# A change to a kernel

A Trainium2 kernel in Tile for eight cores. Each change is traced through the code before it is run; then its result is given, and at the end why.

## The inputs

From the reference program:

~~~python
kernel_name = 'mk_seq_postln_d1_jaxref_r8_450cb3'
_drawn_inputs = setup_float32
def setup_float32(seed: int=0):
    np.random.seed(seed)
    _w = jnp.asarray
    def _L0_attn_setup():
        import jax, jax.numpy as jnp
        import numpy as np
        import math
        EMBED_DIM = 128
        NUM_HEADS = 16
        HEAD_DIM = EMBED_DIM // NUM_HEADS
        key = jax.random.key(0)
        ks = jax.random.split(key, 5)
        B, S, D = (2, 256, EMBED_DIM)
        s = 1.0 / math.sqrt(D)
        x = jax.random.normal(ks[0], (B, S, D), dtype=jnp.float32)
        W_qkv = jax.random.normal(ks[1], (3 * D, D), dtype=jnp.float32) * s
        b_qkv = jax.random.normal(ks[2], (3 * D,), dtype=jnp.float32) * 0.01
        W_out = jax.random.normal(ks[3], (D, D), dtype=jnp.float32) * s
        b_out = jax.random.normal(ks[4], (D,), dtype=jnp.float32) * 0.01
        return {'x': x, 'W_qkv': W_qkv, 'b_qkv': b_qkv, 'W_out': W_out, 'b_out': b_out}
    _L0_attn_in = _L0_attn_setup()
    def _L0_ffn_setup():
        import jax, jax.numpy as jnp
        import numpy as np
        TOP_K = 8
        key = jax.random.key(0)
        ks = jax.random.split(key, 6)
        B, S, D, F, E = (2, 128, 128, 64, 64)
        x = jax.random.normal(ks[0], (B, S, D), dtype=jnp.float32)
        centroids = jax.random.normal(ks[1], (E, D), dtype=jnp.float32) * 0.05
        expert_biases = jnp.zeros((E,), dtype=jnp.float32)
        Ws_up = jax.random.normal(ks[2], (D, F), dtype=jnp.float32) / np.sqrt(D)
        Ws_down = jax.random.normal(ks[3], (F, D), dtype=jnp.float32) / np.sqrt(F)
        W_up = jax.random.normal(ks[4], (E, D, F), dtype=jnp.float32) / np.sqrt(D)
        W_down = jax.random.normal(ks[5], (E, F, D), dtype=jnp.float32) / np.sqrt(F)
        return {'x': x, 'centroids': centroids, 'expert_biases': expert_biases, 'Ws_up': Ws_up, 'Ws_down': Ws_down, 'W_up': W_up, 'W_down': W_down}
    _L0_ffn_in = _L0_ffn_setup()
    _d = {'L0_attn_x': _L0_attn_in['x'], 'L0_attn_W_qkv': _L0_attn_in['W_qkv'], 'L0_attn_b_qkv': _L0_attn_in['b_qkv'], 'L0_attn_W_out': _L0_attn_in['W_out'], 'L0_attn_b_out': _L0_attn_in['b_out'], 'L0_ffn_centroids': _L0_ffn_in['centroids'], 'L0_ffn_expert_biases': _L0_ffn_in['expert_biases'], 'L0_ffn_Ws_up': _L0_ffn_in['Ws_up'], 'L0_ffn_Ws_down': _L0_ffn_in['Ws_down'], 'L0_ffn_W_up': _L0_ffn_in['W_up'], 'L0_ffn_W_down': _L0_ffn_in['W_down']}
    _x0 = _d['L0_attn_x']
    _d['L0_attn_x'] = jax.random.normal(jax.random.fold_in(jax.random.key(0), 1), (4, 1024, 128), dtype=_x0.dtype)
    del _x0
    return _d
def setup_float32(seed=0):
    import zlib
    import numpy as np
    out = dict(_drawn_inputs(seed))
    spreads = {'L0_ffn_expert_biases': (0.0, 0.1)}
    factors = {}
    for name, (base, spread) in spreads.items():
        noise = np.random.default_rng([zlib.crc32(name.encode()), seed]).standard_normal(out[name].shape)
        drawn = base * np.exp(spread * noise) if base else spread * noise
        out[name] = jnp.asarray(drawn.astype(out[name].dtype))
    for name, factor in factors.items():
        out[name] = (out[name] * factor).astype(out[name].dtype)
    return out
def setup_inputs():
    return {k: jnp.asarray(v).astype(jnp.bfloat16) for k, v in setup_float32(0).items()}
~~~

## The kernel

This version passes the check below.

~~~python
from itertools import chain
import numpy as np
import ml_dtypes
import concourse.bass as bass
import concourse.tile as tile
from concourse import mybir
from concourse.masks import make_identity
BF = mybir.dt.bfloat16
F32 = mybir.dt.float32
ACTF = mybir.ActivationFunctionType
ALU = mybir.AluOpType
AX = mybir.AxisListType
ET = mybir.EngineType
S = 1024
H = 16
E = 64
NQ = 512
GROUPS = [(0, 256), (256, 128), (384, 128)]
NA = 384
DIST = [1e9] * H
KD = 12
KF = 25
DIAG_SHIFT = 48.0
RT8 = float(np.sqrt(8.0))
def input_shard_spec():
    return {"L0_attn_x": (("core_a", "core_b"), None, None)}
def _bf(a):
    return np.asarray(a, dtype=np.float32).astype(ml_dtypes.bfloat16)
def _tables():
    slopes = 2.0 ** (-0.5 * np.arange(H))
    ct = np.zeros((128, 3, 4), np.float32)
    tabs = np.zeros((128, S + NQ), np.float32)
    u = np.arange(S)
    halves = (((u // 128) * 128).astype(np.float32), (u % 128).astype(np.float32))
    k = np.arange(128)
    d = np.abs(k[:, None] - k[None, :])
    mask = np.zeros((128, H, 128), np.float32)
    for h in range(H):
        t, g = divmod(h, 4)
        b = 32 * g
        v = slopes[h] * np.sqrt(8.0)
        shift = float(_bf(v * DIAG_SHIFT))
        mask[:, h, :] = np.exp(shift / np.sqrt(8.0) - slopes[h] * d)
        pieces = []
        for _ in range(3):
            p = float(_bf(v))
            pieces.append(p)
            v -= p
        ct[b + 8:b + 11, 0, t] = 1.0
        ct[b + 11, 0, t] = shift
        ct[b + 24, 0, t] = shift
        for w, sg in ((1, 1.0), (2, -1.0)):
            ct[b + 11, w, t] = -1.0
            ct[b + 24, w, t] = 1.0
        for i, p in enumerate(pieces):
            for j in range(2):
                ct[b + 18 + 2 * i + j, 0, t] = p
                tabs[b + 12 + 2 * i + j, :S] = halves[j]
                tabs[b + 18 + 2 * i + j, S:] = -halves[j][:NQ]
                for w, sg in ((1, 1.0), (2, -1.0)):
                    ct[b + 12 + 2 * i + j, w, t] = sg * p
    pt = np.zeros((8, 128, 256), np.float32)
    for core in range(8):
        if core % 2 == 0:
            pt[core, :, :128] = np.eye(128)
        else:
            pt[core, :, 128:] = np.eye(128)[:, ::-1]
    return ct, _bf(tabs), _bf(mask), _bf(pt)
def _segments(q0, q1, hp):
    segs = []
    dist = max(DIST[hp], DIST[hp + 1])
    for kb in range(8):
        a = max(q0, int(max(-1e6, 128 * kb - dist)))
        b = min(q1, int(min(1e6, 128 * kb + 128 + dist)))
        if a >= b:
            continue
        cuts = sorted({a, b} | {x for x in (128 * kb, 128 * kb + 128) if a < x < b})
        for p, q in zip(cuts, cuts[1:]):
            kind = "m" if q <= 128 * kb else ("p" if p >= 128 * kb + 128 else "d")
            segs.append((kb, p, q, kind))
    return segs
def _units(segs, width=512):
    units, cur, used = [], [], 0
    for kb, a, b, kind in segs:
        while a < b:
            n = min(width - used, b - a)
            if n > 0:
                cur.append((kb, a, a + n, kind, used))
                used += n
                a += n
            if used == width:
                units.append((cur, used))
                cur, used = [], 0
    if cur:
        units.append((cur, used))
    return units
def kernel(tc, ins, outs):
    nc = tc.nc
    ct_np, tabs_np, mask_np, pt_np = _tables()
    ct_d = nc.inline_tensor(ct_np, name="ct_tab")
    tabs_d = nc.inline_tensor(tabs_np, name="tabs_tab")
    mask_d = nc.inline_tensor(mask_np.reshape(128, H * 128), name="mask_tab")
    pt_d = nc.inline_tensor(pt_np, name="pt_tab")
    x = ins["L0_attn_x"]
    out = outs[0]
    pid = nc.sync.partition_id()
    cw_d = nc.dram_tensor("cw_scratch", [2, 32, NA], BF)
    with (
        tc.sbuf_pool(name="const", bufs=1) as cst,
        tc.sbuf_pool(name="work", bufs=2) as wk,
        tc.psum_pool(name="psS", bufs=3) as psS,
        tc.psum_pool(name="psO", bufs=1) as psO,
        tc.psum_pool(name="psM", bufs=1) as psM,
    ):
        def st(shape, dt, name):
            return cst.tile(shape, dt, name=name)
        xs = st([128, 8, 128], BF, "xs")
        pt = st([128, 256], BF, "pt")
        wq = st([128, 3, 128], BF, "wq")
        idb = st([128, 128], BF, "idb")
        ctab = st([128, 3, 4], F32, "ctab")
        tabs = st([128, S + NQ], BF, "tabs")
        bcol = st([128, 2], BF, "bcol")
        idpad = st([128, 4, 128], BF, "idpad")
        mask = st([128, H, 128], BF, "mask")
        wo = st([128, 128], BF, "wo")
        bvc = st([128, 1], BF, "bvc")
        boutb = st([128, 128], BF, "boutb")
        cen = st([64, 128], BF, "cen")
        ebias = st([128, E], BF, "ebias")
        wsu = st([128, 64], BF, "wsu")
        wsd = st([64, 128], BF, "wsd")
        wu = st([128, E, 64], BF, "wu")
        wd = st([128, 32, 128], BF, "wd")
        bq = ins["L0_attn_b_qkv"]
        make_identity(nc, idb[:])
        nc.scalar.dma_start(out=wq[:], in_=ins["L0_attn_W_qkv"].rearrange("(a p) d -> p a d", p=128))
        nc.scalar.dma_start(out=xs[:, 0:4, :], in_=x[0, 0:512].rearrange("(b p) d -> p b d", p=128))
        nc.sync.dma_start(out=pt[:], in_=pt_d[bass.ds(pid, 1)].rearrange("o p f -> (o p) f"))
        nc.scalar.dma_start(out=xs[:, 4:8, :], in_=x[0, 512:1024].rearrange("(b p) d -> p b d", p=128))
        nc.sync.dma_start(out=bcol[:], in_=bq[0:256].rearrange("(a c) -> c a", a=2))
        nc.scalar.dma_start(out=ctab[:], in_=ct_d[:, :, :])
        nc.sync.dma_start(out=tabs[:], in_=tabs_d[:, :])
        nc.sync.dma_start(out=mask[:], in_=mask_d[:, :].rearrange("p (h q) -> p h q", h=H))
        nc.sync.dma_start(out=wo[:], in_=ins["L0_attn_W_out"][:, :])
        nc.sync.dma_start(out=bvc[:], in_=bq[256:384].rearrange("(d o) -> d o", o=1))
        nc.sync.dma_start(out=boutb[:], in_=ins["L0_attn_b_out"].rearrange("(o d) -> o d", o=1).partition_broadcast(128))
        nc.sync.dma_start(out=cen[:], in_=ins["L0_ffn_centroids"][:, :])
        nc.sync.dma_start(
            out=ebias[:], in_=ins["L0_ffn_expert_biases"].rearrange("(o e) -> o e", o=1).partition_broadcast(128)
        )
        nc.sync.dma_start(out=wsu[:], in_=ins["L0_ffn_Ws_up"][:, :])
        nc.sync.dma_start(out=wsd[:], in_=ins["L0_ffn_Ws_down"][:, :])
        nc.sync.dma_start(out=wu[:], in_=ins["L0_ffn_W_up"].rearrange("e d f -> d e f"))
        nc.sync.dma_start(out=wd[:], in_=ins["L0_ffn_W_down"].rearrange("(i two) f d -> (two f) i d", two=2))
        wpad = st([128, 2, 4, 128], BF, "wpad")
        nc.vector.memset(wpad[:], 0.0)
        nc.vector.memset(idpad[:], 0.0)
        nc.vector.tensor_copy(
            idpad[:].rearrange("p t (g m) -> p (t g) m", m=32)[:, :, 0:8], idb[:].rearrange("p (h m) -> p h m", m=8)
        )
        vaug = st([128, 8, H, 32], BF, "vaug")
        nc.gpsimd.memset(vaug[:, 0:4], 1.0)
        nc.gpsimd.memset(vaug[:, 4:8], 1.0)
        nhalf = st([128, 4], F32, "nhalf")
        nc.gpsimd.memset(nhalf[:], -0.5)
        warm = st([1, 8], F32, "warm")
        nc.vector.memset(warm[:], 0.0)
        idf = st([128, 128], F32, "idf")
        pf = st([128, 128], F32, "pf")
        cvec = st([128, 3, 4], F32, "cvec")
        xT = st([128, S], BF, "xT")
        qT = st([128, 2, 4, NQ], BF, "qT")
        kT = st([128, 4, S], BF, "kT")
        wvo = st([128, 2, 128], BF, "wvo")
        x1 = st([128, 4, 128], F32, "x1")
        x1T = st([128, NQ], F32, "x1T")
        x1b = st([128, NQ], BF, "x1b")
        cwT = st([64, NQ], BF, "cwT")
        res = st([128, 4, 128], BF, "res")
        sel = st([64, E, 64], BF, "sel")
        cenT = st([128, 64], F32, "cenT")
        biasb = st([128, 128], F32, "biasb")
        cwb = st([128, 32, NA], BF, "cwb")
        osb = [st([128, 4, n], F32, f"osb{g}") for g, (_, n) in enumerate(GROUPS)]
        def s_tile(name):
            return psS.tile([128, 2, 512], F32, name=name, tag="S")
        sus = []
        for g, (c0, n) in enumerate(GROUPS):
            for t in range(4):
                ua = _units(_segments(c0, c0 + n, 4 * t))
                ub = _units(_segments(c0, c0 + n, 4 * t + 2))
                m = max(len(ua), len(ub))
                for i in range(m):
                    sus.append((g, t, [u[i] if i < len(u) else None for u in (ua, ub)], i == 0, i == m - 1))
        first = {}
        lastu = {}
        for i, (g, t, us, _, _) in enumerate(sus):
            for hh in range(2):
                if us[hh] is not None:
                    lastu[(g, t, hh)] = i
        def scores(i):
            g, t, us, _, _ = sus[i]
            tiles = []
            work = [[], []]
            for hh in range(2):
                if us[hh] is None:
                    tiles.append(None)
                    continue
                sp = s_tile("sp")
                tiles.append(sp)
                for kb, a, b, kind, off in us[hh][0]:
                    for e in range(2):
                        work[hh].append((sp[:, e, off:off + b - a], 32 * (2 * hh + e), kb, a, b, kind))
            for j in range(0, max(len(w) for w in work), 2):
                for hh in range(2):
                    for o, r0, kb, a, b, kind in work[hh][j:j + 2]:
                        kk = KD if kind == "d" else KF
                        nc.tensor.matmul(
                            o, lhsT=kT[r0:r0 + kk, t, kb * 128:(kb + 1) * 128],
                            rhs=qT[r0:r0 + kk, 1 if kind == "m" else 0, t, a:b],
                            start=True, stop=True,
                        )
            return tiles
        def exps(i, tiles):
            g, t, us, _, _ = sus[i]
            ps = []
            for hh in range(2):
                if us[hh] is None:
                    ps.append(None)
                    continue
                unit, used = us[hh]
                p = wk.tile([128, 2, 512], BF, name="p", tag="p", bufs=6)
                nc.scalar.activation(p[:, :, 0:used], tiles[hh][:, :, 0:used], ACTF.Exp, scale=float(1.0 / RT8))
                ps.append(p)
            return ps
        def masks(i, ps):
            g, t, us, _, _ = sus[i]
            for hh in range(2):
                if us[hh] is None:
                    continue
                hp = 4 * t + 2 * hh
                p = ps[hh]
                for kb, a, b, kind, off in us[hh][0]:
                    if kind == "d":
                        m0 = a - 128 * kb
                        nc.vector.tensor_mul(
                            p[:, :, off:off + b - a], p[:, :, off:off + b - a], mask[:, hp:hp + 2, m0:m0 + b - a]
                        )
        oacc = {}
        def pvs(i, ps):
            g, t, us, fst, lst = sus[i]
            c0, n = GROUPS[g]
            if fst:
                oacc[0] = psO.tile([128, n], F32, name="o", tag="O")
            o = oacc[0]
            work = [[], []]
            for hh in range(2):
                if us[hh] is None:
                    continue
                merged = []
                for kb, a, b, kind, off in us[hh][0]:
                    if merged and merged[-1][0] == kb and merged[-1][2] == a:
                        merged[-1][2] = b
                    else:
                        merged.append([kb, a, b, off])
                for mi, (kb, a, b, off) in enumerate(merged):
                    last = lastu[(g, t, hh)] == i and mi == len(merged) - 1
                    for e in range(2):
                        work[hh].append((kb, a, b, off, 2 * hh + e, e, last))
            for j in range(0, max(len(w) for w in work), 2):
                for hh in range(2):
                    for kb, a, b, off, gi, e, last in work[hh][j:j + 2]:
                        key = (g, t, gi)
                        nc.tensor.matmul(
                            o[32 * gi:32 * gi + 32, a - c0:b - c0],
                            lhsT=vaug[:, kb, 4 * t + gi, :], rhs=ps[hh][:, e, off:off + b - a],
                            start=key not in first, stop=last, skip_group_check=True,
                            tile_position=(0, 32 * gi),
                        )
                        first[key] = True
            if lst:
                nc.vector.tensor_copy(osb[g][:, t, :], o[:])
        with tc.manual_schedule(engines={ET.PE, ET.Activation, ET.DVE}):
            nc.scalar.activation(warm[:], warm[:], ACTF.Exp)
            wT = psM.tile([128, 3, 128], BF, name="wT", tag="M")
            for a in range(3):
                nc.tensor.transpose(wT[:, a, :], wq[:, a, :], idb[:])
            for a in range(2):
                nc.vector.tensor_copy(
                    wpad[:, a].rearrange("p t (g m) -> p (t g) m", m=32)[:, :, 0:8],
                    wT[:, a, :].rearrange("p (h m) -> p h m", m=8),
                )
            nc.scalar.copy(wvo[:, 0, :], wT[:, 2, :])
            xps = []
            for half in range(2):
                xp = s_tile("xp")[:, 0, :]
                xps.append(xp)
                for j in range(4):
                    b = half * 4 + j
                    o = xp[:, j * 128:(j + 1) * 128]
                    nc.tensor.matmul(o, lhsT=xs[:, b, :], rhs=pt[:, 0:128], start=True, stop=False)
                    nc.tensor.matmul(o, lhsT=xs[:, 7 - b, :], rhs=pt[:, 128:256], start=False, stop=True)
                if half == 0:
                    nc.vector.tensor_copy(xT[:, 0:256], xps[0][:, 0:256])
                    nc.vector.tensor_copy(xT[:, 256:512], xps[0][:, 256:512])
                    bp = psO.tile([128, 4, 2], F32, name="bp", tag="O")
                    for t in range(4):
                        nc.tensor.matmul(bp[:, t, :], lhsT=idpad[:, t, :], rhs=bcol[:], start=True, stop=True)
                    for w, a in ((0, 1), (1, 0), (2, 0)):
                        nc.vector.tensor_add(cvec[:, w, :], ctab[:, w, :], bp[:, :, a])
                    k0 = s_tile("k0")
                    for c in (0, 256):
                        nc.tensor.matmul(k0[:, 0, c:c + 256], lhsT=wpad[:, 1, 0, :], rhs=xT[:, c:c + 256], start=True, stop=True)
                        nc.tensor.matmul(k0[:, 1, c:c + 256], lhsT=wpad[:, 0, 0, :], rhs=xT[:, c:c + 256], start=True, stop=True)
            nc.scalar.copy(xT[:, 512:1024], xps[1])
            def evac_k(t, ps, c0, a, b):
                nc.vector.scalar_tensor_tensor(
                    kT[:, t, c0 + a:c0 + b], ps[:, a:b], cvec[:, 0, t:t + 1], tabs[:, c0 + a:c0 + b], op0=ALU.add, op1=ALU.add
                )
            def proj_k(t, c0, ps):
                nc.tensor.matmul(ps, lhsT=wpad[:, 1, t, :], rhs=xT[:, c0:c0 + 512], start=True, stop=True)
                evac_k(t, ps, c0, 0, 512)
            def evac_q(t, ps, w, a, b):
                nc.vector.scalar_tensor_tensor(
                    qT[:, w, t, a:b], ps[:, a:b], cvec[:, 1 + w, t:t + 1], tabs[:, S + a:S + b],
                    op0=ALU.add, op1=ALU.add if w == 0 else ALU.subtract,
                )
            def proj_v(half, ps):
                for j in range(4):
                    kb = half * 4 + j
                    nc.tensor.matmul(
                        ps[:, j * 128:(j + 1) * 128], lhsT=xT[:, kb * 128:(kb + 1) * 128], rhs=wvo[:, 0, :], start=True, stop=True
                    )
                nc.vector.tensor_copy(
                    vaug[:, half * 4:half * 4 + 4, :, 0:8], ps.rearrange("p (b h m) -> p b h m", b=4, m=8)
                )
            q0 = k0[:, 1, :]
            evac_k(0, k0[:, 0, :], 0, 0, 256)
            for w in range(2):
                evac_q(0, q0, w, 0, 256)
            tiles = scores(0)
            evac_k(0, k0[:, 0, :], 0, 256, 512)
            m1 = psM.tile([128, 512], F32, name="m1", tag="M")
            proj_v(0, m1[:])
            for w in range(2):
                evac_q(0, q0, w, 256, 512)
            def fill_setup():
                ps = psM.tile([128, 512], F32, name="f", tag="M")
                proj_k(0, 512, ps[:])
                yield
                ps = psM.tile([128, 512], F32, name="f", tag="M")
                proj_v(1, ps[:])
                yield
                for t in range(1, 4):
                    ps = psM.tile([128, 512], F32, name="f", tag="M")
                    proj_k(t, 0, ps[:])
                    yield
                    ps = psM.tile([128, 512], F32, name="f", tag="M")
                    nc.tensor.matmul(ps[:], lhsT=wpad[:, 0, t, :], rhs=xT[:, 0:512], start=True, stop=True)
                    for w in range(2):
                        evac_q(t, ps[:], w, 0, 512)
                    yield
                    ps = psM.tile([128, 512], F32, name="f", tag="M")
                    proj_k(t, 512, ps[:])
                    yield
                nc.vector.tensor_copy(idf[:], idb[:])
                nc.vector.tensor_add(pf[:], pt[:, 0:128], pt[:, 128:256])
                nc.gpsimd.tensor_copy(sel[:], idb[0:64, 0:64].unsqueeze(2).broadcast_to([64, E, 64]))
                ps = psM.tile([128, 128], BF, name="f", tag="M")
                nc.tensor.transpose(ps[:], wo[:], idb[:])
                nc.vector.tensor_copy(wvo[:, 1, :], ps[:])
                bvr = wk.tile([128, 128], BF, name="bvr", tag="bvr")
                nc.vector.tensor_copy(bvr[:], bvc[:].broadcast_to([128, 128]))
                yield
                ps = psM.tile([128, 128], F32, name="f", tag="M")
                nc.tensor.matmul(ps[:], lhsT=bvr[:], rhs=wvo[:, 1, :], start=True, stop=True)
                nc.vector.tensor_add(biasb[:], ps[:], boutb[:])
                yield
                ps = psM.tile([128, 64], BF, name="f", tag="M")
                nc.tensor.transpose(ps[:], cen[:], idb[0:64, 0:64])
                nc.vector.tensor_copy(cenT[:], ps[:])
                yield
            def fill_post(g):
                c0, n = GROUPS[g]
                nt = n // 128
                j0 = c0 // 128
                ats = []
                for j in range(nt):
                    ot = psM.tile([128, 4, 128], F32, name="ot", tag="M")
                    for t in range(4):
                        nc.tensor.transpose(ot[:, t, :], osb[g][:, t, j * 128:(j + 1) * 128], idf[:])
                    ov = ot[:].rearrange("p t (g m) -> p (t g) m", m=32)
                    rden = wk.tile([128, H, 1], F32, name="rden", tag="rden")
                    nc.vector.reciprocal(rden[:], ov[:, :, 8:9])
                    at = wk.tile([128, H, 8], BF, name="at", tag="at")
                    nc.vector.tensor_mul(at[:], ov[:, :, 0:8], rden[:].broadcast_to([128, H, 8]))
                    ats.append(at)
                    yield
                aT = psM.tile([128, nt, 128], BF, name="aT", tag="M")
                for j in range(nt):
                    nc.tensor.transpose(aT[:, j, :], ats[j][:].rearrange("p h m -> p (h m)"), idb[:])
                attT = wk.tile([128, nt, 128], BF, name="attT", tag="attT")
                nc.vector.tensor_copy(attT[:], aT[:])
                yield
                z = psM.tile([128, nt, 128], F32, name="z", tag="M")
                for j in range(nt):
                    jj = j0 + j
                    nc.tensor.matmul(z[:, j, :], lhsT=pt[:, 0:128], rhs=xs[:, jj, :], start=True, stop=False)
                    nc.tensor.matmul(z[:, j, :], lhsT=pt[:, 128:256], rhs=xs[:, 7 - jj, :], start=False, stop=False)
                    nc.tensor.matmul(z[:, j, :], lhsT=attT[:, j, :], rhs=wvo[:, 1, :], start=False, stop=True)
                zsb = wk.tile([128, nt, 128], F32, name="zsb", tag="zsb")
                nc.vector.tensor_add(zsb[:], z[:], biasb[:].unsqueeze(1).broadcast_to([128, nt, 128]))
                yield
                stats = wk.tile([128, nt, 6], F32, name="stats", tag="stats")
                mv = wk.tile([128, nt, 2], F32, name="mv", tag="mv")
                for j in range(nt):
                    nc.vector.bn_stats(stats[:, j, :], zsb[:, j, :])
                    nc.vector.bn_aggr(mv[:, j, :], stats[:, j, :])
                rstd = rstd_of(mv, nt)
                for j in range(nt):
                    nc.vector.tensor_scalar(
                        x1[:, j0 + j, :], zsb[:, j, :], mv[:, j, 0:1], rstd[:, j:j + 1], op0=ALU.subtract, op1=ALU.mult
                    )
                yield
                xt = psM.tile([128, nt, 128], F32, name="xt", tag="M")
                for j in range(nt):
                    nc.tensor.transpose(xt[:, j, :], x1[:, j0 + j, :], pf[:])
                nc.vector.tensor_copy(x1T[:, c0:c0 + n], xt[:].rearrange("p j q -> p (j q)"))
                nc.vector.tensor_copy(x1b[:, c0:c0 + n], x1T[:, c0:c0 + n])
                yield
                af = psM.tile([128, nt, E], F32, name="af", tag="M")
                for j in range(nt):
                    nc.tensor.matmul(
                        af[:, j, :], lhsT=x1T[:, c0 + j * 128:c0 + (j + 1) * 128], rhs=cenT[:], start=True, stop=True
                    )
                bi = wk.tile([128, nt, E], F32, name="bi", tag="bi")
                nc.vector.tensor_add(bi[:], af[:], ebias[:].unsqueeze(1).broadcast_to([128, nt, E]))
                top = wk.tile([128, nt, 8], F32, name="top", tag="top")
                rep = wk.tile([128, nt, E], F32, name="rep", tag="rep")
                for j in range(nt):
                    nc.vector.max(top[:, j, :], bi[:, j, :])
                    nc.vector.match_replace(
                        out=rep[:, j, :], in_to_replace=top[:, j, :], in_values=bi[:, j, :], imm_value=-3.0e38
                    )
                msk = wk.tile([128, nt, E], F32, name="msk", tag="msk")
                nc.vector.tensor_tensor(msk[:], rep[:], bi[:], op=ALU.not_equal)
                yield
                sg = wk.tile([128, nt, E], F32, name="sg", tag="sg")
                nc.scalar.activation(sg[:], af[:], ACTF.Tanh, scale=0.5)
                w2 = wk.tile([128, nt, E], F32, name="w2", tag="w2")
                nc.vector.tensor_scalar(sg[:], sg[:], 0.5, 0.5, op0=ALU.mult, op1=ALU.add)
                nc.vector.tensor_mul(w2[:], sg[:], msk[:])
                sm = wk.tile([128, nt, 1], F32, name="sm", tag="sm")
                nc.vector.tensor_reduce(sm[:], w2[:], axis=AX.X, op=ALU.add)
                nc.vector.tensor_scalar(sm[:], sm[:], 1e-8, None, op0=ALU.add)
                nc.vector.reciprocal(sm[:], sm[:])
                cw = wk.tile([128, nt, E], BF, name="cw", tag="cw")
                nc.vector.tensor_mul(cw[:], w2[:], sm[:].broadcast_to([128, nt, E]))
                yield
                cT = psM.tile([64, nt, 128], BF, name="cT", tag="M")
                for j in range(nt):
                    nc.tensor.transpose(cT[:, j, :], cw[:, j, :], idb[:])
                nc.vector.tensor_copy(cwT[:, c0:c0 + n], cT[:].rearrange("p j q -> p (j q)"))
                if g < len(GROUPS) - 1:
                    nc.sync.dma_start(
                        out=cw_d[:, :, c0:c0 + n].rearrange("two i n -> i two n"), in_=cwT[:, c0:c0 + n]
                    )
                if g == len(GROUPS) - 2:
                    for c in range(4):
                        for e2 in range(2):
                            nc.sync.dma_start(
                                out=cwb[64 * e2:64 * e2 + 64, 8 * c:8 * c + 8].rearrange("p i n -> p (i n)"),
                                in_=cw_d[e2, 8 * c:8 * c + 8].rearrange("i n -> (i n)").unsqueeze(0).partition_broadcast(64),
                            )
                yield
            def rstd_of(mv, nt):
                vpe = wk.tile([128, nt], F32, name="vpe", tag="vpe")
                nc.vector.tensor_scalar(vpe[:], mv[:, :, 1], 1e-5, None, op0=ALU.add)
                rstd = wk.tile([128, nt], F32, name="rstd", tag="rstd")
                nc.gpsimd.tensor_tensor(rstd[:], vpe[:], nhalf[:, 0:nt], op=ALU.pow)
                return rstd
            fill = fill_setup()
            pend = None
            for i in range(len(sus)):
                if i and sus[i][0] != sus[i - 1][0]:
                    pvs(*pend)
                    fill = chain(fill, fill_post(sus[i - 1][0]))
                    pend = None
                ps = exps(i, tiles)
                next(fill, None)
                if pend is not None:
                    pvs(*pend)
                if i + 1 < len(sus):
                    tiles = scores(i + 1)
                masks(i, ps)
                if sus[i][0] > 0:
                    next(fill, None)
                pend = (i, ps)
            pvs(*pend)
            for _ in fill:
                pass
            fill = fill_post(len(GROUPS) - 1)
            def moe_b(fill):
                c0, n = NA, NQ - NA
                nt = n // 128
                j0 = c0 // 128
                pool, tag = psM, "M"
                npu = 1024 // n
                nu = 32 // npu
                hss = {}
                def up(u):
                    ut = s_tile("up")
                    uv = ut[:].rearrange("p a b -> p (a b)").rearrange("p (i n) -> p i n", n=n)
                    for i in range(npu):
                        pr = u * npu + i
                        nc.tensor.matmul(
                            uv[:, i, :], lhsT=wu[:, 2 * pr:2 * pr + 2, :].rearrange("p e f -> p (e f)"),
                            rhs=x1b[:, c0:c0 + n], start=True, stop=True,
                        )
                    hs = wk.tile([128, npu, n], BF, name="hs", tag="hs", bufs=3)
                    nc.scalar.activation(hs[:], uv, ACTF.Silu)
                    return hs
                sht = s_tile("sh")
                sh = sht[0:64, 0, 0:n]
                nc.tensor.matmul(sh, lhsT=wsu[:], rhs=x1b[:, c0:c0 + n], start=True, stop=True)
                shs = wk.tile([64, n], BF, name="shs", tag="shs")
                nc.scalar.activation(shs[:], sh, ACTF.Silu)
                hss[0] = up(0)
                dn = pool.tile([128, nt, 128], F32, name="dn", tag=tag)
                for j in range(nt):
                    nc.tensor.matmul(
                        dn[:, j, :], lhsT=pf[:], rhs=x1[:, j0 + j, :], start=(j == 0), stop=False, skip_group_check=True
                    )
                for j in range(nt):
                    nc.tensor.matmul(
                        dn[:, j, :], lhsT=shs[:, j * 128:(j + 1) * 128], rhs=wsd[:], start=False, stop=False,
                        skip_group_check=True,
                    )
                gss = {}
                def down(u):
                    for i in range(npu):
                        pr = u * npu + i
                        for j in range(nt):
                            nc.tensor.matmul(
                                dn[:, j, :], lhsT=gss[u][:, i, j * 128:(j + 1) * 128], rhs=wd[:, pr, :],
                                start=False, stop=(pr == 31), skip_group_check=True,
                            )
                for u in range(nu):
                    if u + 1 < nu:
                        hss[u + 1] = up(u + 1)
                    gs = wk.tile([128, npu, n], BF, name="gs", tag="gs", bufs=3)
                    bt = s_tile("bc")
                    bv = bt[:].rearrange("p a b -> p (a b)").rearrange("p (i n) -> p i n", n=n)
                    for i in range(npu):
                        pr = u * npu + i
                        nc.tensor.matmul(
                            bv[:, i, :], lhsT=sel[:, 2 * pr:2 * pr + 2, :].rearrange("p e f -> p (e f)"),
                            rhs=cwT[:, c0:c0 + n], start=True, stop=True,
                        )
                    nc.vector.tensor_mul(gs[:], hss[u][:], bv)
                    gss[u] = gs
                    next(fill, None)
                    if u >= 1:
                        down(u - 1)
                down(nu - 1)
                for _ in fill:
                    pass
                norm_out(dn, j0, nt)
            def moe_a(fill):
                nt = NA // 128
                def up(u):
                    ut = s_tile("up")
                    for i in range(2):
                        pr = 2 * u + i
                        nc.tensor.matmul(
                            ut[:, i, 0:NA], lhsT=wu[:, 2 * pr:2 * pr + 2, :].rearrange("p e f -> p (e f)"),
                            rhs=x1b[:, 0:NA], start=True, stop=True,
                        )
                    hs = wk.tile([128, 2, NA], BF, name="hsa", tag="hsa", bufs=4)
                    nc.scalar.activation(hs[:], ut[:, :, 0:NA], ACTF.Silu)
                    return hs
                dn = psO.tile([128, NA], F32, name="dna", tag="O")
                def down(u, gs):
                    for i in range(2):
                        pr = 2 * u + i
                        nc.tensor.matmul(dn[:], lhsT=wd[:, pr, :], rhs=gs[:, i, :], start=False, stop=(pr == 31))
                sh = s_tile("sh")[0:64, 0, 0:NA]
                nc.tensor.matmul(sh, lhsT=wsu[:], rhs=x1b[:, 0:NA], start=True, stop=True)
                shs = wk.tile([64, NA], BF, name="shsa", tag="shsa", bufs=1)
                nc.scalar.activation(shs[:], sh, ACTF.Silu)
                hs = up(0)
                nc.tensor.matmul(dn[:], lhsT=wsd[:], rhs=shs[:], start=True, stop=False)
                prev = None
                for u in range(16):
                    nxt = up(u + 1) if u < 15 else None
                    next(fill, None)
                    gs = wk.tile([128, 2, NA], BF, name="gsa", tag="gsa", bufs=3)
                    nc.vector.tensor_mul(gs[:], hs[:], cwb[:, 2 * u:2 * u + 2, :])
                    if prev is not None:
                        down(*prev)
                    prev = (u, gs)
                    hs = nxt
                down(*prev)
                for _ in fill:
                    pass
                ds = wk.tile([128, NA], F32, name="dsa", tag="dsa", bufs=1)
                nc.vector.tensor_add(ds[:], dn[:], x1T[:, 0:NA])
                yield
                dt = psO.tile([128, nt, 128], F32, name="dta", tag="O")
                for j in range(nt):
                    nc.tensor.transpose(dt[:, j, :], ds[:, j * 128:(j + 1) * 128], idf[:])
                yield
                norm_out(dt, 0, nt)
                yield
            def norm_out(dn, j0, nt):
                stats = wk.tile([128, nt, 6], F32, name="stats2", tag="stats2")
                mv = wk.tile([128, nt, 2], F32, name="mv2", tag="mv2")
                for j in range(nt):
                    nc.vector.bn_stats(stats[:, j, :], dn[:, j, :])
                    nc.vector.bn_aggr(mv[:, j, :], stats[:, j, :])
                rstd = rstd_of(mv, nt)
                for j in range(nt):
                    nc.vector.tensor_scalar(
                        res[:, j0 + j, :], dn[:, j, :], mv[:, j, 0:1], rstd[:, j:j + 1], op0=ALU.subtract, op1=ALU.mult
                    )
            every_a = st([128, 8, NA], BF, "every_a")
            every_b = st([128, 8, NQ - NA], BF, "every_b")
            o4 = out.rearrange("(b) (hf j p) d -> p b hf j d", hf=2, p=128)
            pieces = [(every_a, 0, NA), (every_b, NA, NQ - NA)]
            def send(cc, k):
                ev, c0, n = pieces[k]
                cc.remote_dma_broadcast_einops(
                    ev[:], res[:].rearrange("p j d -> p (j d)")[:, c0:c0 + n],
                    remote_sem=cc.sems[k], repeat="R p f -> S p R f",
                )
            def store(cc, k):
                ev, c0, n = pieces[k]
                cc.wait_inc(cc.sems[k], 16, acquire=[ev[:]])
                for j in range(n // 128):
                    jj = c0 // 128 + j
                    for hf in range(2):
                        dj = jj if hf == 0 else 3 - jj
                        src = ev[:, :, j * 128:(j + 1) * 128].rearrange("p (b hf) d -> p b hf d", hf=2)
                        (nc.sync if hf == 0 else nc.scalar).dma_start(out=o4[:, :, hf, dj, :], in_=src[:, :, hf, :])
            with tc.collective(replica_groups=[list(range(8))], shared_outs=[every_a[:], every_b[:]], sems=2) as cc:
                tail = moe_a(fill)
                next(tail)
                moe_b(tail)
                send(cc, 0)
                send(cc, 1)
                store(cc, 0)
                store(cc, 1)
~~~

## The check

Each version is built for the chip and then run in the instruction-level simulator with its race detector on. The run must end, and the outputs must be finite and agree with the reference within bounds. A version can fail by a data race, a semaphore race, a deadlock, NaN or inf, wrong values, a read of memory that it has not written, or a refusal by the build. The simulator fills memory that was never written with NaN and refuses most reads of bytes that still belong to an earlier tile. Tile gives a tile its slot at its first write; tiles of one tag take their slots in the order in which the code first writes them, while other ready work may be reordered; a deadlock over slots is found when the kernel is built.

## Change 1, to the kernel above

~~~diff
--- before.py
+++ after.py
@@ -15,7 +15,7 @@
 H = 16
 E = 64
 NQ = 512
-GROUPS = [(0, 256), (256, 128), (384, 128)]
+GROUPS = [(0, 384), (384, 128)]
 NA = 384
 DIST = [1e9] * H
 KD = 12
@@ -182,6 +182,7 @@
         cenT = st([128, 64], F32, "cenT")
         biasb = st([128, 128], F32, "biasb")
         cwb = st([128, 32, NA], BF, "cwb")
+        at = [st([128, n // 128, H, 8], BF, f"at{g}") for g, (_, n) in enumerate(GROUPS)]
         osb = [st([128, 4, n], F32, f"osb{g}") for g, (_, n) in enumerate(GROUPS)]
         def s_tile(name):
             return psS.tile([128, 2, 512], F32, name=name, tag="S")
@@ -281,7 +282,7 @@
                         first[key] = True
             if lst:
                 nc.vector.tensor_copy(osb[g][:, t, :], o[:])
-        with tc.manual_schedule(engines={ET.PE, ET.Activation, ET.DVE}):
+        with tc.manual_schedule(engines={ET.PE, ET.Activation}):
             nc.scalar.activation(warm[:], warm[:], ACTF.Exp)
             wT = psM.tile([128, 3, 128], BF, name="wT", tag="M")
             for a in range(3):
@@ -338,16 +339,17 @@
             q0 = k0[:, 1, :]
             evac_k(0, k0[:, 0, :], 0, 0, 256)
             for w in range(2):
-                evac_q(0, q0, w, 0, 256)
+                evac_q(0, q0, w, 0, 384)
             tiles = scores(0)
             evac_k(0, k0[:, 0, :], 0, 256, 512)
             m1 = psM.tile([128, 512], F32, name="m1", tag="M")
             proj_v(0, m1[:])
             for w in range(2):
-                evac_q(0, q0, w, 256, 512)
+                evac_q(0, q0, w, 384, 512)
             def fill_setup():
                 ps = psM.tile([128, 512], F32, name="f", tag="M")
                 proj_k(0, 512, ps[:])
+                nc.vector.tensor_copy(idf[:], idb[:])
                 yield
                 ps = psM.tile([128, 512], F32, name="f", tag="M")
                 proj_v(1, ps[:])
@@ -364,7 +366,6 @@
                     ps = psM.tile([128, 512], F32, name="f", tag="M")
                     proj_k(t, 512, ps[:])
                     yield
-                nc.vector.tensor_copy(idf[:], idb[:])
                 nc.vector.tensor_add(pf[:], pt[:, 0:128], pt[:, 128:256])
                 nc.gpsimd.tensor_copy(sel[:], idb[0:64, 0:64].unsqueeze(2).broadcast_to([64, E, 64]))
                 ps = psM.tile([128, 128], BF, name="f", tag="M")
@@ -381,25 +382,26 @@
                 nc.tensor.transpose(ps[:], cen[:], idb[0:64, 0:64])
                 nc.vector.tensor_copy(cenT[:], ps[:])
                 yield
+            def norm_t(g, t):
+                nt = GROUPS[g][1] // 128
+                ot = psM.tile([128, nt, 128], F32, name="ot", tag="M")
+                for j in range(nt):
+                    nc.tensor.transpose(ot[:, j, :], osb[g][:, t, j * 128:(j + 1) * 128], idf[:])
+                ov = ot[:].rearrange("p j (g m) -> p j g m", m=32)
+                rden = wk.tile([128, nt, 4, 1], F32, name="rden", tag="rden")
+                nc.vector.reciprocal(rden[:], ov[:, :, :, 8:9])
+                nc.vector.tensor_mul(
+                    at[g][:, :, 4 * t:4 * t + 4, :], ov[:, :, :, 0:8], rden[:].broadcast_to([128, nt, 4, 8])
+                )
             def fill_post(g):
                 c0, n = GROUPS[g]
                 nt = n // 128
                 j0 = c0 // 128
-                ats = []
-                for j in range(nt):
-                    ot = psM.tile([128, 4, 128], F32, name="ot", tag="M")
-                    for t in range(4):
-                        nc.tensor.transpose(ot[:, t, :], osb[g][:, t, j * 128:(j + 1) * 128], idf[:])
-                    ov = ot[:].rearrange("p t (g m) -> p (t g) m", m=32)
-                    rden = wk.tile([128, H, 1], F32, name="rden", tag="rden")
-                    nc.vector.reciprocal(rden[:], ov[:, :, 8:9])
-                    at = wk.tile([128, H, 8], BF, name="at", tag="at")
-                    nc.vector.tensor_mul(at[:], ov[:, :, 0:8], rden[:].broadcast_to([128, H, 8]))
-                    ats.append(at)
-                    yield
+                norm_t(g, 3)
+                yield
                 aT = psM.tile([128, nt, 128], BF, name="aT", tag="M")
                 for j in range(nt):
-                    nc.tensor.transpose(aT[:, j, :], ats[j][:].rearrange("p h m -> p (h m)"), idb[:])
+                    nc.tensor.transpose(aT[:, j, :], at[g][:, j].rearrange("p h m -> p (h m)"), idb[:])
                 attT = wk.tile([128, nt, 128], BF, name="attT", tag="attT")
                 nc.vector.tensor_copy(attT[:], aT[:])
                 yield
@@ -482,6 +484,7 @@
                 return rstd
             fill = fill_setup()
             pend = None
+            ready, ready_next = [], []
             for i in range(len(sus)):
                 if i and sus[i][0] != sus[i - 1][0]:
                     pvs(*pend)
@@ -491,11 +494,15 @@
                 next(fill, None)
                 if pend is not None:
                     pvs(*pend)
+                    ready, ready_next = ready_next, []
                 if i + 1 < len(sus):
                     tiles = scores(i + 1)
                 masks(i, ps)
-                if sus[i][0] > 0:
-                    next(fill, None)
+                for gt in ready:
+                    norm_t(*gt)
+                ready = []
+                if sus[i][4] and sus[i][1] < 3:
+                    ready_next.append(sus[i][:2])
                 pend = (i, ps)
             pvs(*pend)
             for _ in fill:
~~~

### Trace

1. Hunks in order.
 - `GROUPS`: (0,384),(384,128); alters units, `osb`, and every `nt` in `fill_post`.
 - New `at` list in `cst`, bufs 1: [128,3,16,8] and [128,1,16,8] BF.
 - `manual_schedule` loses `ET.DVE`.
 - `evac_q` for t=0 splits at 384 instead of 256.
 - The `idf` copy moves to the first fill step.
 - `norm_t(g, t)`: `ot` in tag "M", `rden`, writes to `at[g]`; `fill_post` now normalizes only t=3 itself.
 - `ready`/`ready_next` queue in the main loop; the second `next(fill)` is dropped.

2. Units for group 0. Each kb contributes 384 columns, so 8·384 = 3072 = 6 units of 512 per t and pair. Unit 0: kb0 d(0,128), p(128,384), kb1 m(0,128). Unit 1: kb1 d(128,256), p(256,384), kb2 m(0,256). Unit 2: kb2 d(256,384), kb3 m(0,384). Unit 5 ends with kb7. Diagonal blocks are never cut, so `m0` is 0. Group 1 has 8·128 = 1024, two units per t. So i=0..23 is group 0, i=24..31 group 1. Each `sp` half is 512 fp32, one bank, and no matmul is wider than 384 columns.

3. Does `scores(0)` read q or k not yet written? It reads `kT` columns 0:256 (kb0, kb1) and `qT` 0:384. `evac_k(0,...,0,256)` and `evac_q(0, q0, w, 0, 384)` stand before it for both w. At i=0, `scores(1)` needs kb2, evacuated by the 256:512 call. `scores(3)` at i=2 needs kb4; `proj_k(0, 512)` ran in fill 0. t=1 starts with `scores(6)` at i=5; its three fills ran at i=2,3,4. t=2 needs i=11, its fills at 5,6,7; t=3 needs i=17, fills 8,9,10. `vaug` blocks 4–7 come from fill 1 and are first used by `pvs(3)` at i=4. Columns 384:512 for t=0 are written in setup. All written first.

4. `pvs` accumulation. `o` is [128,384] F32, 1536 bytes, one bank. The first matmul per quadrant is kb0 merged to (0,384), with `start=True`, covering every column. Then kb1 (0,128) accumulates, unit 1 brings kb1 (128,384), and so on. The Trainium skill's PSUM page says first_mm clears the bank across the written quadrants only; the four `gi` quadrants are separate and each opens once per (g,t). Group 1 likewise starts with its full 128 columns. Sums are sound.

5. Is `norm_t` called for each t exactly once, after `osb` is filled? At i=5 (last unit of t=0) `ready_next` gets (0,0). At i=6 `pvs(*pend)` runs unit 5 with `lst` and copies into `osb[0][:, 0]`; then `ready` becomes [(0,0)] and `norm_t(0,0)` follows. Likewise at i=12 and 18. t=3 is excluded by `sus[i][1] < 3`. At i=24 the group switch runs `pvs(23)`, then `fill_post(0)` starts with `norm_t(0, 3)`. fill_setup has 14 steps (2 + 9 + 3), exhausted well before i=24. Group 1: (1,0) at i=26, (1,1) at 28, (1,2) at 30; `pvs(31)` after the loop, then `norm_t(1,3)` inside `moe_a`. At i=24 `pend` is None, so the swap is skipped, but both lists are empty then. All `at` slices are written before the `aT` transposes.

6. Old name: does `fill_post` still bind `at` locally, which would shadow the list? The line `at = wk.tile(...)` is removed and `at[g]` is only read or indexed, so the closure sees the list. `idf` is written at i=0, `norm_t` first reads it at i=6. `pf`, `wvo[:, 1]`, `biasb` and `cenT` are done by i=13.

7. Tag "M", bufs 1: can an `ot` land between a tile's write and its last read? `fill_post(0)` steps at i=24..31: norm, aT, z, stats, xt, af, sg, cT. `af` spans two steps: written at i=29, read by the Tanh at i=30. `norm_t` calls fall at i=26, 28, 30; at i=29 `ready` is empty, and at i=30 the Tanh is issued in `next(fill, None)` before `norm_t(1,2)`. So `ot` follows the last reader of `af`. On ACT, the Tanh stands behind `exps(30)`, whose scores PE issued at i=29. No cycle. z and xt are consumed within their own steps.

8. Remaining slot questions with DVE unordered. Tile still tracks the RAW/WAR dependencies and creates the semaphores; `manual_schedule` governed only order. Could automatic order strand a slot? `k0` in tag "S" (three slots) is read by `evac_k` and `evac_q` after `scores(0)`. `scores(0)` takes the two `xp` slots, and `k0`'s remaining readers need nothing from `scores(1)`. `o` in psO is released by the `osb` copy, needing only earlier PE work. `gs`, `gsa` and `hs` are consumed by PE in code order. `dna`, then `dta`, share "O" as before, with the add between. No DVE instruction waits on a PE instruction that waits behind it.

9. Operands of `norm_t`. `ot` with nt=3 is 3·128·4 = 1536 bytes, one bank. `ov` is [128,nt,4,32]; the mul has shapes [128,nt,4,8] for `at` slice, `ov` and broadcast `rden`: three free dims, which fits the three 3-D patterns the Trainium skill gives for the tensor_tensor layout. Only one input is PSUM, as its VectorE rule requires. The output is BF in SBUF. Column 32·gi+m gives head 4t+gi, matching `4 * t:4 * t + 4`; column 8 is the ones column, so the denominator is right.

10. Other nt=3 tiles: `z` and `xt` 1536 bytes, `af` 768, `aT` and `cT` 768; one bank each. In `z` each j's three matmuls finish before the next `start=True`, so a cleared bit loses no partial sum. `wk` tags grow by about 5 KB and `at` adds 1024 bytes. Const is near 118 KB and work near 52 KB, about 170 KB against roughly 208 KiB: ample.

11. The DRAM scratch: `g < len(GROUPS) - 1` and `g == len(GROUPS) - 2` both hold for g=0, so `cw_d` gets columns 0:384 in one store and the `cwb` loads follow in the same step. NA=384 is fully covered. `moe_a` runs `fill_post(1)`'s 8 steps within its 16 trips, and `moe_b` starts afterwards, so `cwT` and `x1b` 384:512 exist. Collective lines and semaphores are untouched.

12. Weighing: no fault was found. The riskiest access is `ot` reusing the single "M" bank among the fill tiles, notably against `af`; the trip count closes it, since the Tanh at i=30 precedes `norm_t(1,2)`. Automatic DVE order leaves a small residue. The forecast is a pass.

Verdict before the run: it passes the check (chance of passing: 87 in 100).

### Result

The version passed the check.

## Why change 1 passed

A near version read memory that it had not written, or went out of bounds:

~~~text
concourse.bass_interp.WorkerFailure: Worker process crashed during simulation: 1 (exit code 1), 2 (exit code 1), 3 (exit code 1), 5 (exit code 1), 7 (exit code 1), 8 (exit code 1)
Worker 1 raised RuntimeError: Attempt to read data for sbuf tensor qT_165 (id: 32) accessed memory that's partially uninitialized
(The other workers' errors are in this exception's `raised`, and on stderr.)
~~~

From that version to this one:

~~~diff
--- before.py
+++ after.py
@@ -340,5 +340,5 @@
             evac_k(0, k0[:, 0, :], 0, 0, 256)
             for w in range(2):
-                evac_q(0, q0, w, 0, 256)
+                evac_q(0, q0, w, 0, 384)
             tiles = scores(0)
             evac_k(0, k0[:, 0, :], 0, 256, 512)
@@ -346,5 +346,5 @@
             proj_v(0, m1[:])
             for w in range(2):
-                evac_q(0, q0, w, 256, 512)
+                evac_q(0, q0, w, 384, 512)
             def fill_setup():
                 ps = psM.tile([128, 512], F32, name="f", tag="M")
~~~

The place that could most easily have broken is `scores(0)`. With `GROUPS` starting at `(0, 384)`, unit 0 holds kb0 over columns 0:384 and kb1 over 0:128. The kb0 part of kind "p" is one matmul with `rhs=qT[r0:r0 + kk, 1 if kind == "m" else 0, t, a:b]` and a:b = 128:384.

Those columns must already be written where the code issues the read. `evac_q(0, q0, w, 0, 384)` stands before `tiles = scores(0)`, for both values of w. The later `evac_q(0, q0, w, 384, 512)` supplies only columns that group 0 does not read.

The near version wrote 0:256 before `scores(0)` and 256:512 after it. Its kb0 matmul over 128:384 therefore met 256:384 unwritten. The message names `qT` as "partially uninitialized". It does not name the reader, but of the reads of `qT` issued before the second pair of `evac_q` calls, only the kb0 matmuls over 128:384 (one per head) reach past column 255. The passing kernel before the change was safe with 256 because its first group was `(0, 256)`.

The rule comes from the check's description and the message: a matmul's read of `qT` columns not yet written, as here, is refused. Tile tracks dependencies in traced order, so a write placed after its reader is not one that reader waits for.

On a chip. No chip run of this version is shown, and a pass in the simulator leaves that open.

The trace in hindsight. The forecast was right. Step 3 decided it: it lists the reads of `scores(0)` as "`qT` 0:384" and finds `evac_q(0, q0, w, 0, 384)` ahead of them, which is exactly what the near version lacked. Step 10 is false on one number: "`wk` tags grow by about 5 KB"; counting two buffers per tag and the removed `at` tag, growth is just under 4 KB before padding. Its totals of 118 KB and 52 KB recount correctly. Step 8 says that `hs` is consumed by PE, which is false: `nc.vector.tensor_mul(gs[:], hss[u][:], bv)` reads it on DVE, and PE consumes only `gs` and `gsa`. Step 8 also rested on a guess about how the builder orders DVE once `ET.DVE` leaves `manual_schedule`; the pass settles this build in the simulator only. Steps 5 and 7 recount correctly, with `af` at i=29, the Tanh at i=30 and `norm_t(1,2)` after it.

To carry over. When a query group is widened, list the columns the first score unit reads and check that every evacuation covering them stands before that unit in the code, including split points written as bare numbers.
